# A change to a kernel

A Trainium2 kernel in raw Bass. Each change is traced through the code before it is run; then its result is given, and at the end why.

## The inputs

From the reference program:

~~~python
kernel_name = 'mk_decoder_postln_d1_seqx_r8_f8f59e'
~~~

The reference program's inputs, by name, type and shape:

~~~text
x: float32 [16, 100, 128]
ctx_1024: float32 [16, 1444, 128]
fside_Bx16_0: float32 [16, 16]
L0_attn_g_norm: float32 [128]
L0_attn_w_qkv: float32 [128, 384]
L0_attn_b_qkv: float32 [384]
L0_attn_w_proj: float32 [128, 128]
L0_attn_b_proj: float32 [128]
L0_xattn_ln1_w: float32 [128]
L0_xattn_ln1_b: float32 [128]
L0_xattn_ln2_w: float32 [128]
L0_xattn_ln2_b: float32 [128]
L0_xattn_Wq: float32 [128, 1024]
L0_xattn_Wkv: float32 [128, 2048]
L0_xattn_Wout: float32 [1024, 128]
L0_ffn_w_q: float32 [128, 2048]
L0_ffn_bn_gamma: float32 [2048]
L0_ffn_bn_beta: float32 [2048]
L0_ffn_keys: float32 [8, 32, 2, 128]
L0_ffn_down_embed: float32 [1024, 128]
L0_ffn_up_embed: float32 [1024, 128]
~~~

## The kernel

This version passes the check below. Parts that the changes do not touch are left out, as marked.

~~~python
from contextlib import ExitStack
import concourse.bass as bass
from concourse import mybir
F32 = mybir.dt.float32
F16 = mybir.dt.float16
BF16 = mybir.dt.bfloat16
U32 = mybir.dt.uint32
ALU = mybir.AluOpType
ACT = mybir.ActivationFunctionType
AX_X = mybir.AxisListType.X
P = 128
B, S, D = 16, 100, 128
NT = B * S
G = 4
NG = B // G
T = 1444
TF = T // P
TR = T - TF * P
NTILE = TF + 1
H, DH = 16, 64
# ... lines 21 to 26 left out
ATT_SCALE = LN3 / float(D) ** 0.5
# ... lines 28 to 32 left out
def front(nc, a, m, ps):
    with ExitStack() as ctx:
        def sb(name, shape, dt=F32):
            return ctx.enter_context(nc.sbuf_tensor(name, shape, dt))
# ... lines 37 to 60 left out
        wk_t, wq_t, wv_t, wout = (sb(n, [DH, H, D]) for n in ("wk_t", "wq_t", "wv_t", "wout"))
        wk_d, ksum = sb("wk_d", [D, H, DH]), sb("ksum", [D, H])
        prod = sb("prod", [D, H, D])
        fold_k, fold_v = sb("fold_k", [D, D]), sb("fold_v", [D, D])
        side, kbar = sb("side", [D, B, H]), sb("kbar", [D, H])
        ident, nhalf = m["ident"], m["nhalf"]
        cx = m["context"]
        w2h, sc1, kb, x1 = m["w2h"], m["sc1"], m["kb"], m["x1"]
        qa_hi, qa_lo, ln_hi, ln_lo = m["qa_hi"], m["qa_lo"], m["ln_hi"], m["ln_lo"]
        ld_x = [sem(f"ld_x{c}") for c in range(NG)]
# ... lines 71 to 81 left out
        prod_ps, prod_done, qa_ps, qa_hi_done, qa_lo_done = (sem(n) for n in ("prod_ps", "prod_done", "qa_ps", "qa_hi_done", "qa_lo_done"))
        wvo_ps, wvo_done, w2_ps = sem("wvo_ps"), sem("wvo_done"), sem("w2_ps")
        ksum_done, kb_ps, kbar_done = sem("ksum_done"), sem("kb_ps"), sem("kbar_done")
        block = ctx.enter_context(nc.Block())
        def bank(k, parts, shape):
            names = " ".join("abc"[: len(shape)])
            n = 1
            for s in shape:
                n *= s
            v = ps[0:parts, k, 0:n]
            if len(shape) == 1:
                return v
            return v.rearrange(f"p ({names}) -> p {names}", **dict(zip("abc", shape)))
        def of(c):
            return slice(c * G, (c + 1) * G)
# ... lines 97 to 100 left out
        first, second = Batch(None, 0), Batch(None, 1)
# ... lines 102 to 104 left out
        def _(sp):
            def tokens_in(c):
                sp.dma_start(x_tok[:, of(c), :], a["x"].rearrange("b s d -> s b d")[:, of(c), :]).then_inc(ld_x[c], 16)
# ... lines 108 to 113 left out
            context_load(sp, cx, a, first)
# ... lines 115 to 119 left out
            sp.dma_start(wv_t[:, :, :], a["wv_t"]).then_inc(ld_v, 16)
            sp.dma_start(wout[:, :, :], a["wout_t"]).then_inc(ld_v, 16)
            context_load(sp, cx, a, second)
            sp.dma_start(side[:, :, :].rearrange("p b h -> p (b h)"),
                         a["fside_Bx16_0"].rearrange("b h -> (b h)").rearrange("(a n) -> a n", a=1).to_broadcast([D, B * H])).then_inc(ld_side, 16)
            context_turned(sp, cx, first, 0)
            context_turned(sp, cx, first, 1)
        @block.gpsimd
        def _(pool):
            def tokens_rstd(c):
                pool.wait_ge(square_chain, 3 * c + 3)
                pool.tensor_tensor(out=rr[:, of(c)], in0=ms[:, of(c)], in1=nhalf[0:S, 0:G], op=ALU.pow).then_inc(rr_done, 1)
            def norm_rstd(c):
                pool.wait_ge(stats_chain, 4 * c + 4)
                pool.tensor_tensor(out=rstd2[:, c, :, :].rearrange("s r b -> s (r b)"), in0=var2[:, c, :, :].rearrange("s r b -> s (r b)"),
                                   in1=nhalf[0:S, 0:2 * G], op=ALU.pow).then_inc(rstd_done, 1)
            pool.memset(nhalf[:, :], -0.5).then_inc(const_chain, 1)
# ... lines 137 to 140 left out
            context_init(pool, cx)
# ... lines 142 to 144 left out
            for c in range(NG):
                tokens_rstd(c)
            pool.wait_ge(const_chain, 3)
            pool.wait_ge(ld_w, LD_W)
            pool.tensor_scalar(fold_k[:, :], ident[:, :], w1_col[:, 0:1], None, ALU.mult).then_inc(fold_done, 1)
            pool.wait_ge(fold_done, 1)
            pool.tensor_scalar(fold_k[0:1, 1:D], w1_col[0:1, 0:1].to_broadcast([1, D - 1]), -1.0, None, ALU.mult).then_inc(fold_done, 1)
            pool.memset(fold_k[:, 0:1], 0.0).then_inc(fold_done, 1)
            pool.wait_ge(fold_done, 3)
            pool.tensor_copy(fold_v[:, :], fold_k[:, :]).then_inc(fold_done, 1)
# ... lines 155 to 165 stand in the diff
            def tokens_scaled(c):
                act.wait_ge(rr_done, c + 1)
                for b in range(c * G, (c + 1) * G):
                    ins = act.activation(xr[:, b, :], x_tok[:, b, :], ACT.Identity, scale=rr[:, b:b + 1])
                ins.then_inc(xr_done, 1)
            def hT_out(c):
                act.wait_ge(hT_ps, c + 1)
                act.activation(hT[:, tok(c)], bank(c, D, (G * S,)), ACT.Identity, scale=g_col[:, 0:1]).then_inc(hT_done, 1)
            def v_out(c):
                act.wait_ge(v_ps, c + 1)
                act.activation(v_sb[:, of(c), :], bank(c, S, (G, D)), ACT.Copy).then_inc(v_done, 1)
            def exponents(c):
                act.wait_ge(max_chain, 2 * c + 2)
                for j in range(G):
                    b = c * G + j
                    act.activation(prob[:, b, :], bank(c, S, (G, S))[:, j, :], ACT.Exp, bias=nb[:, b:b + 1],
                                   scale=ATT_SCALE, accum_out=rs[:, b:b + 1]).then_inc(exp_done, 1)
            def probT_out(c):
                act.wait_ge(pT_ps, c + 1)
                act.activation(probT[:, of(c), :], bank(c, S, (G, S)), ACT.Copy).then_inc(pT_done, 1)
            def oT_out(c):
                act.wait_ge(o_ps, c + 1)
                act.activation(oT[:, tok(c)], bank(c, D, (G * S,)), ACT.Identity, bias=b_qkv[:, 2:3]).then_inc(o_done, 1)
            def twice_normed(c):
                act.wait_ge(shift_done, c + 1)
                for j in range(G):
                    ins = act.activation(xn[:, c * G + j, :], z[:, c * G + j, :], ACT.Identity,
                                         bias=shift2[:, c, 1, j:j + 1], scale=rstd2[:, c, 1, j:j + 1])
                ins.then_inc(xn_done, 1)
            def once_normed(c):
                for j in range(G):
                    act.activation(x1[:, c * G + j, :], z[:, c * G + j, :], ACT.Identity,
                                   bias=shift2[:, c, 0, j:j + 1], scale=rstd2[:, c, 0, j:j + 1])
            def queries_hi(c):
                act.wait_ge(ln_done, c + 1)
                act.activation(ln_hi[:, tok(c)], lnT[:, tok(c)], ACT.Copy).then_inc(ln_split, 1)
            def prod_out(k):
                act.wait_ge(prod_ps, k + 1)
                act.activation(prod[:, of(k), :], bank(4 + k, D, (4, D)), ACT.Copy).then_inc(prod_done, 1)
            def qa_hi_out(k):
                act.wait_ge(qa_ps, k + 1)
                act.activation(qa_hi[:, of(k), :], bank(4 + k, D, (4, D)), ACT.Copy, scale=QA).then_inc(qa_hi_done, 1)
            for c in range(NG):
                tokens_scaled(c)
                if c == 0:
                    act.wait_ge(ld_w, LD_W)
# ... lines 212 to 253 stand in the diff
            for k in range(NG):
                act.wait_ge(w2_ps, k + 1)
                act.activation(w2h[:, of(k), 0:D], bank(4 + k, D, (4, D)), ACT.Copy)
        @block.vector
        def _(dve):
            def squares(c):
                dve.wait_ge(ld_x[c], 16)
                if c:
                    dve.wait_ge(square_chain, 3 * c)
                dve.tensor_tensor(out=sq[:, :, :], in0=x_tok[:, of(c), :], in1=x_tok[:, of(c), :], op=ALU.mult).then_inc(square_chain, 1)
                dve.wait_ge(square_chain, 3 * c + 1)
                dve.tensor_reduce(ms[:, of(c)], sq[:, :, :], AX_X, ALU.add).then_inc(square_chain, 1)
                dve.wait_ge(square_chain, 3 * c + 2)
                dve.tensor_scalar(ms[:, of(c)], ms[:, of(c)], 1.0 / D, EPS_RMS, ALU.mult, ALU.add).then_inc(square_chain, 1)
            def doubled(c):
                dve.scalar_tensor_tensor(out=z[:, of(c), :], in0=x_tok[:, of(c), :], scalar=2.0, in1=wide(bp_row[:, :], G),
                                         op0=ALU.mult, op1=ALU.add).then_inc(x2b_done, 1)
            def rotated(c, n):
                dst = (qT, kT)[n]
                dve.wait_ge(qk_ps, 2 * c + n + 1)
                if c or n:
                    dve.wait_ge(qk_done, 2 * c + n)
                dve.scalar_tensor_tensor(out=rot_a[:, :, :], in0=bank(4 + 2 * n, D, (G, S)), scalar=b_qkv[:, n:n + 1],
                                         in1=wide(cos_t, G), op0=ALU.add, op1=ALU.mult).then_inc(rot_done, 1)
                dve.scalar_tensor_tensor(out=rot_b[:, :, :], in0=bank(5 + 2 * n, D, (G, S)), scalar=b_swap[:, n:n + 1],
                                         in1=wide(sin_t, G), op0=ALU.add, op1=ALU.mult).then_inc(rot_done, 1)
                dve.wait_ge(rot_done, 4 * c + 2 * n + 2)
                dve.tensor_tensor(out=dst[:, tok(c)].rearrange("d (a s) -> d a s", a=G),
                                  in0=rot_a[:, :, :], in1=rot_b[:, :, :], op=ALU.add).then_inc(qk_done, 1)
            def maxima(c):
                dve.wait_ge(sc_ps, c + 1)
                dve.tensor_reduce(mx[:, of(c)], bank(c, S, (G, S)), AX_X, ALU.max).then_inc(max_chain, 1)
                dve.wait_ge(max_chain, 2 * c + 1)
                dve.tensor_scalar(nb[:, of(c)], mx[:, of(c)], -ATT_SCALE, None, ALU.mult).then_inc(max_chain, 1)
            def weights(c):
                dve.wait_ge(exp_done, (c + 1) * G)
                dve.reciprocal(rc[:, of(c)], rs[:, of(c)]).then_inc(prob_chain, 1)
                dve.wait_ge(prob_chain, 2 * c + 1)
                dve.tensor_tensor(out=prob[:, of(c), :], in0=prob[:, of(c), :],
                                  in1=rc[:, of(c)].rearrange("s (b a) -> s b a", a=1).to_broadcast([S, G, S]),
                                  op=ALU.mult).then_inc(prob_chain, 1)
            def stats(c):
                dve.wait_ge(y_ps, c + 1)
                dve.wait_ge(x2b_done, c + 1)
                dve.tensor_tensor(out=z[:, of(c), :], in0=bank(c, S, (G, D)), in1=z[:, of(c), :], op=ALU.add).then_inc(stats_chain, 1)
                dve.wait_ge(stats_chain, 4 * c + 1)
                for j in range(G):
                    ins = dve.bn_stats(bst[:, c * G + j, :], z[:, c * G + j, :])
                ins.then_inc(stats_chain, 1)
                dve.wait_ge(stats_chain, 4 * c + 2)
                for j in range(G):
                    ins = dve.bn_aggr(mv[:, c * G + j, :], bst[:, c * G + j, :])
                ins.then_inc(stats_chain, 1)
                dve.wait_ge(stats_chain, 4 * c + 3)
                dve.tensor_scalar(var2[:, c, 0, :], mv[:, of(c), 1], EPS, None, ALU.add)
                dve.tensor_scalar(var2[:, c, 1, :], mv[:, of(c), 1], 1.0 + EPS, EPS * EPS, ALU.mult, ALU.add).then_inc(stats_chain, 1)
            def shifts(c):
                dve.wait_ge(rstd_done, c + 1)
                for r in range(2):
                    ins = dve.scalar_tensor_tensor(out=shift2[:, c, r, :], in0=mv[:, of(c), 0], scalar=-1.0, in1=rstd2[:, c, r, :],
                                                   op0=ALU.mult, op1=ALU.mult)
                ins.then_inc(shift_done, 1)
            def queries_out(c):
                dve.wait_ge(ln_ps, c + 1)
                dve.tensor_scalar(lnT[:, tok(c)], bank(c, D, (G * S,)), w2_col[:, 0:1], b2_col[:, 0:1],
                                  ALU.mult, ALU.add).then_inc(ln_done, 1)
            def queries_lo(c):
                dve.wait_ge(ln_split, c + 1)
                dve.tensor_tensor(out=ln_lo[:, tok(c)], in0=lnT[:, tok(c)], in1=ln_hi[:, tok(c)], op=ALU.subtract)
            def qa_lo_out(k):
                dve.wait_ge(qa_hi_done, k + 1)
                dve.scalar_tensor_tensor(out=qa_lo[:, of(k), :], in0=bank(4 + k, D, (4, D)), scalar=QA, in1=qa_hi[:, of(k), :],
                                         op0=ALU.mult, op1=ALU.subtract).then_inc(qa_lo_done, 1)
# ... lines 327 to 331 left out
            rotated(0, 0)
            rotated(0, 1)
            dve.wait_ge(ld_late, LD_LATE)
            doubled(0)
            doubled(1)
            dve.wait_ge(cx.init_done, 3)
            for part in range(4):
                context_stats(dve, cx, first, part)
# ... lines 340 to 386 stand in the diff
            dve.tensor_tensor(out=kb[:, :, :], in0=side[:, :, :],
                              in1=kbar[:, :].rearrange("d (a h) -> d a h", a=1).to_broadcast([D, B, H]), op=ALU.mult)
        @block.tensor
        def _(pe):
            def turned_x(c):
                pe.wait_ge(xr_done, c + 1)
                for j in range(G):
                    last = pe.transpose(bank(c, D, (G, S))[:, j, :], xr[:, c * G + j, :], ident[0:S, 0:S])
                last.then_inc(hT_ps, 1)
            def queries_keys(c, n):
                pe.wait_ge(hT_done, c + 1)
                if c:
                    pe.wait_ge(qk_done, 2 * (c - 1) + n + 1)
                pe.matmul(bank(4 + 2 * n, D, (G * S,)), w_qkv[:, n * D:(n + 1) * D], hT[:, tok(c)], start=True, stop=True)
                pe.matmul(bank(5 + 2 * n, D, (G * S,)), w_swap[:, n * D:(n + 1) * D], hT[:, tok(c)], start=True, stop=True).then_inc(qk_ps, 1)
            def values(c):
                pe.wait_ge(hT_done, c + 1)
                for j in range(G):
                    b = c * G + j
                    last = pe.matmul(bank(c, S, (G, D))[:, j, :], hT[:, b * S:(b + 1) * S], w_qkv[:, 2 * D:3 * D], start=True, stop=True)
                last.then_inc(v_ps, 1)
            def scores(c):
                pe.wait_ge(qk_done, 2 * (c + 1))
                pe.wait_ge(v_done, c + 1)
                for j in range(G):
                    bs = slice((c * G + j) * S, (c * G + j + 1) * S)
                    last = pe.matmul(bank(c, S, (G, S))[:, j, :], qT[:, bs], kT[:, bs], start=True, stop=True)
                last.then_inc(sc_ps, 1)
            def prob_turned(c):
                pe.wait_ge(prob_chain, 2 * c + 2)
                for j in range(G):
                    last = pe.transpose(bank(c, S, (G, S))[:, j, :], prob[:, c * G + j, :], ident[0:S, 0:S])
                last.then_inc(pT_ps, 1)
            def weighted(c):
                pe.wait_ge(pT_done, c + 1)
                for j in range(G):
                    b = c * G + j
                    last = pe.matmul(bank(c, D, (G, S))[:, j, :], v_sb[:, b, :], probT[:, b, :], start=True, stop=True)
                last.then_inc(o_ps, 1)
            def projected(c):
                pe.wait_ge(o_done, c + 1)
                for j in range(G):
                    b = c * G + j
                    last = pe.matmul(bank(c, S, (G, D))[:, j, :], oT[:, b * S:(b + 1) * S], w_proj[:, :], start=True, stop=True)
                last.then_inc(y_ps, 1)
            def ln_turned(c):
                pe.wait_ge(xn_done, c + 1)
                for j in range(G):
                    last = pe.transpose(bank(c, D, (G, S))[:, j, :], xn[:, c * G + j, :], ident[0:S, 0:S])
                last.then_inc(ln_ps, 1)
            def keys_with_queries(k):
                pe.wait_ge(qk_done, 2 * NG - 1 if k < 2 else 2 * NG)
                for j in range(4):
                    h = 4 * k + j
                    last = pe.matmul(bank(4 + k, D, (4, D))[:, j, :], wk_t[:, h, :], wq_t[:, h, :], start=True, stop=True)
                last.then_inc(prod_ps, 1)
            def keys_folded(k):
                pe.wait_ge(prod_done, k + 1)
# ... lines 445 to 450 stand in the diff
            queries_keys(0, 0)
            turned_x(1)
# ... lines 453 to 504 stand in the diff
            pe.wait_ge(wvo_done, NG)
            for k in range(NG):
                pe.matmul(bank(4 + k, D, (4 * D,)), fold_v[:, :], prod[:, of(k), :].rearrange("d h n -> d (h n)"), start=True, stop=True).then_inc(w2_ps, 1)
class Batch:
    def __init__(self, i, off):
        self.i, self.off = i, off
    def val(self, coef, const):
        v = coef * self.off + const
        return v if self.i is None else self.i * (2 * coef) + v
    def next(self, n=1):
        return Batch(self.i, self.off + n)
    def is_last(self):
        return self.i is None and self.off == B - 1
    @property
    def par(self):
        return self.off % 2
    def index(self):
        return self.val(1, 0)
class Context:
    def __init__(self, sb, sem):
        self.raw = [sb(f"raw{i}", [P, NTILE, D]) for i in range(2)]
        self.cst = sb("cst", [P, NTILE, 6])
        self.cmv = [sb(f"cmv{i}", [P, NTILE, 2]) for i in range(2)]
        self.cve = sb("cve", [P, NTILE])
        self.crs = [sb(f"crs{i}", [P, NTILE]) for i in range(2)]
        self.xh = sb("xh", [P, NTILE, D])
        self.xa_hi = [sb(f"xa_hi{i}", [P, NTILE, D], F16) for i in range(2)]
# ... lines 532 to 538 stand in the diff
        self.ctx_ld = [sem(f"ctx_ld{i}") for i in range(2)]
        self.init_done, self.ctx_stat, self.ctx_rstd, self.xh_done = (sem(n) for n in ("init_done", "ctx_stat", "ctx_rstd", "xh_done"))
        self.xa_hi_done, self.xa_lo_done = sem("xa_hi_done"), sem("xa_lo_done")
        self.xa_mix_done, self.rows_done = sem("xa_mix_done"), sem("rows_done")
        self.pv_done = sem("pv_done")
        self.dve_waited = sem("dve_waited")
def context_init(pool, c):
    pool.memset(c.xh[:, :, :], 1.0).then_inc(c.init_done, 1)
    for i in range(2):
        pool.memset(c.cmv[i][:, :, :], 1.0).then_inc(c.init_done, 1)
# ... lines 549 to 553 left out
def context_load(sp, c, a, bt):
    src = a["ctx_1024"][bass.ds(bt.index(), 1), :, :].rearrange("a t d -> (a t) d")
    sp.dma_start(c.raw[bt.par][:, 0:TF, :],
                 src[0:TF * P, :].rearrange("(p j) d -> p j d", j=TF)).then_inc(c.ctx_ld[bt.par], 16)
    for k in range(COPIES):
        sp.dma_start(c.raw[bt.par][k * TR:(k + 1) * TR, TF, :], src[TF * P:T, :]).then_inc(c.ctx_ld[bt.par], 16)
def context_stats(dve, c, bt, part):
    if part == 0:
        dve.wait_ge(c.ctx_ld[bt.par], bt.val(8 * (1 + COPIES), 16 * (1 + COPIES) - 8 * (1 + COPIES) * bt.par))
        if bt.off >= 2:
            dve.wait_ge(c.xh_done, bt.val(1, -1))
            dve.wait_ge(c.ctx_rstd, bt.val(1, 0))
    if part < 3:
        for n in range(4 * part, 4 * part + 4):
            r = rows_of(n)
            ins = dve.bn_stats(c.cst[0:r, n, :], c.raw[bt.par][0:r, n, :])
        if part == 2:
            ins.then_inc(c.ctx_stat, 1)
    else:
        dve.wait_ge(c.ctx_stat, bt.val(3, 1))
        dve.sem_inc(c.dve_waited, 1)
        for n in range(NTILE):
            r = rows_of(n)
            ins = dve.bn_aggr(c.cmv[bt.par][0:r, n, :], c.cst[0:r, n, :])
        ins.then_inc(c.ctx_stat, 1)
        dve.wait_ge(c.ctx_stat, bt.val(3, 2))
        if bt.off >= 1:
            dve.wait_ge(c.ctx_rstd, bt.val(1, 0))
        dve.tensor_scalar(c.cve[:, :], c.cmv[bt.par][:, :, 1], EPS, None, ALU.add).then_inc(c.ctx_stat, 1)
def context_rstd(pool, c, nhalf, bt):
    pool.wait_ge(c.ctx_stat, bt.val(3, 3))
    if bt.off >= 2:
        pool.wait_ge(c.xh_done, bt.val(1, -1))
    pool.tensor_tensor(out=c.crs[bt.par][:, :], in0=c.cve[:, :], in1=nhalf[:, 0:NTILE], op=ALU.pow).then_inc(c.ctx_rstd, 1)
def context_norm(dve, c, bt, part):
    if part == 0:
        dve.wait_ge(c.ctx_rstd, bt.val(1, 1))
        if bt.off >= 1:
            dve.wait_ge(c.xa_lo_done, bt.val(1, 0))
            dve.wait_ge(c.xa_mix_done, bt.val(1, 0))
    for n in range(4 * part, 4 * part + 4):
        r = rows_of(n)
        ins = dve.tensor_scalar(c.xh[0:r, n, 1:D], c.raw[bt.par][0:r, n, 1:D], c.cmv[bt.par][0:r, n, 0:1],
                                c.crs[bt.par][0:r, n:n + 1], ALU.subtract, ALU.mult)
    if part == 2:
# ... lines 599 to 616 stand in the diff
    sp.dma_start_transpose(dst[bt.par][:, :].rearrange("d (n q) -> d n q", q=P),
                           src[bt.par][:, :, :].rearrange("q n d -> q (n d)")).then_inc(c.xT_ld, 16)
def context_hi(act, c, bt):
    act.wait_ge(c.xh_done, bt.val(1, 1))
    if bt.off >= 2:
        act.wait_ge(c.pv_done, NM * (bt.off - 1))
    act.activation(c.xa_hi[bt.par][:, :, :], c.xh[:, :, :], ACT.Copy).then_inc(c.xa_hi_done, 1)
def context_mix(dve, c, bt):
    dve.wait_ge(c.xa_hi_done, bt.val(1, 1))
    if bt.off >= 2:
        dve.wait_ge(c.pv_done, NM * (bt.off - 1))
    dve.scalar_tensor_tensor(out=c.xa_mix[bt.par][:, :], in0=c.xa_hi[bt.par][:, TF, :], scalar=c.lo_rows[:, 0:1],
                             in1=c.xh[:, TF, :], op0=ALU.mult, op1=ALU.add).then_inc(c.xa_mix_done, 1)
def context_lo(pool, c, bt):
    pool.wait_ge(c.xa_hi_done, bt.val(1, 1))
    if bt.off >= 2:
        pool.wait_ge(c.pv_done, NM * (bt.off - 1))
    pool.tensor_tensor(out=c.xa_lo[bt.par][:, :, :], in0=c.xh[:, :, :], in1=c.xa_hi[bt.par][:, :, :],
                       op=ALU.subtract).then_inc(c.xa_lo_done, 1)
# ... lines 636 to 639 left out
E_BUF, P_BUF, N_BUF = 2, 3, 4
# ... lines 641 to 682 left out
def cross(nc, a, m, ps):
    with ExitStack() as ctx:
        def sb(name, shape, dt=F32):
            return ctx.enter_context(nc.sbuf_tensor(name, shape, dt))
        def sem(name):
            return ctx.enter_context(nc.semaphore(name))
        nhalf = m["nhalf"]
# ... lines 690 to 695 left out
        nmax, bias = sb("nmax", [P, N_BUF]), sb("bias", [P, N_BUF])
# ... lines 697 to 703 left out
        cx = m["context"]
        xa_mix, xT_hi, xT_lo, xT_ld = cx.xa_mix, cx.xT_hi, cx.xT_lo, cx.xT_ld
        xa_hi, xa_lo, xh_done, xa_hi_done, xa_lo_done, pv_done, dve_waited = (
            cx.xa_hi, cx.xa_lo, cx.xh_done, cx.xa_hi_done, cx.xa_lo_done, cx.pv_done, cx.dve_waited)
# ... lines 708 to 723 left out
        def _(sp):
# ... lines 725 to 741 left out
            sp.wait_ge(xh_done, 1)
            context_load(sp, cx, a, Batch(None, 2))
            sp.wait_ge(pad_done, P_BUF)
            for t in range(ALL_TILES):
# ... lines 746 to 748 left out
                if i == 0 and b + 3 < B:
                    sp.wait_ge(xh_done, b + 2)
# ... lines 751 to 756 left out
        def _(pool):
# ... lines 758 to 762 left out
            def queries_lo(b, g):
                cols = slice(g * 4 * S, (g + 1) * 4 * S)
                pool.wait_ge(q_hi_done, 4 * b + g + 1)
                if b >= 2:
                    pool.wait_ge(s_rdy, NM * (b - 1))
                pool.tensor_tensor(out=q_lo[b % 2][:, cols], in0=q32[:, cols], in1=q_hi[b % 2][:, cols],
                                   op=ALU.subtract).then_inc(q_lo_done, 1)
# ... lines 770 to 780 left out
            def y_rstd_pow(b):
                pool.wait_ge(y_norm, 4 * b + 3)
                pool.tensor_tensor(out=yrs[:, :], in0=yve[:, :], in1=nhalf[0:S, 0:1], op=ALU.pow).then_inc(y_rstd, 1)
# ... lines 784 to 788 left out
            for t in range(ALL_TILES + DRAIN):
# ... lines 790 to 795 left out
                for kind, of, g in jobs_of(t):
                    if kind == "q":
                        queries_lo(of, g)
                    elif g == len(Y_SLOTS) - 1:
                        y_rstd_pow(of)
# ... lines 801 to 804 left out
                if i == 8 and b + 2 < B:
                    context_rstd(pool, cx, nhalf, Batch(None, b + 2))
                if i in NORM_SLOTS and b + 2 < B:
                    context_norm(pool, cx, Batch(None, b + 2), NORM_SLOTS.index(i))
                if i == 5 and more:
                    context_lo(pool, cx, Batch(None, b + 1))
        @block.scalar
        def _(act):
            def exponent(t):
# ... lines 814 to 818 left out
                act.activation(e32[t % E_BUF][rows, :], score_banks(t)[rows, 0:T], ACT.Exp,
                               bias=bias[rows, t % N_BUF:t % N_BUF + 1]).then_inc(e_done, 1)
            def high_half(t):
# ... lines 822 to 825 left out
                act.activation(p[t % P_BUF][rows, 0:TF * P], e32[t % E_BUF][rows, 0:TF * P], ACT.Copy).then_inc(hi_done, 1)
# ... lines 827 to 829 left out
                act.activation(p[t % P_BUF][rows, TF * P:TF * P + 2 * TR].rearrange("q (c k) -> q c k", c=2),
                               e32[t % E_BUF][rows, TF * P:T].rearrange("q (c k) -> q c k", c=1).to_broadcast([n, 2, TR]),
                               ACT.Copy).then_inc(again_hi, 1)
            def take_values(t):
# ... lines 834 to 838 left out
                act.activation(uT[:, cols], ps[:, 6, 0:cols.stop - cols.start], ACT.Copy).then_inc(u_done, 1)
            def take_queries(b, g):
# ... lines 841 to 844 left out
                for j in range(4):
                    h = 4 * g + j
                    ins = act.activation(q32[:, h * S:(h + 1) * S], job_bank[:, j * S:(j + 1) * S], ACT.Identity,
                                         bias=kb_cur[:, h:h + 1], scale=sc_cur[:, h:h + 1])
                ins.then_inc(q_taken, 1)
            def queries_hi(b, g):
                cols = slice(g * 4 * S, (g + 1) * 4 * S)
                if b >= 2:
                    act.wait_ge(s_rdy, NM * (b - 1))
                act.wait_ge(q_taken, 4 * b + g + 1)
# ... lines 855 to 861 stand in the diff
                if 0 <= v < ALL_TILES and group_end(v):
                    take_values(v)
                if t < ALL_TILES:
                    exponent(t)
                asked = [j for j in jobs_of(t) if j[0] == "q"]
                for _, of, g in asked:
                    take_queries(of, g)
                if t < ALL_TILES:
                    high_half(t)
                for _, of, g in asked:
                    queries_hi(of, g)
                if i == 4 and b + 1 < B:
                    context_hi(act, cx, Batch(None, b + 1))
        @block.vector
        def _(dve):
            def maximum(t):
# ... lines 878 to 883 left out
                dve.tensor_scalar(bias[rows, k:k + 1], nmax[rows, k:k + 1], HEADROOM, None, ALU.add).then_inc(bias_done, 1)
# ... lines 885 to 912 left out
                    dve.wait_ge(y_taken, len(Y_SLOTS) * (b + 1))
                    dve.bn_stats(yst[:, :], acc[:, :]).then_inc(y_norm, 1)
                    dve.wait_ge(y_norm, 4 * b + 1)
                    dve.sem_inc(dve_waited, 1)
                    dve.bn_aggr(ymv[:, :], yst[:, :]).then_inc(y_norm, 1)
                    dve.wait_ge(y_norm, 4 * b + 2)
                    dve.tensor_scalar(yve[:, :], ymv[:, 1:2], EPS, None, ALU.add).then_inc(y_norm, 1)
            def layer_norm(b):
                dve.wait_ge(y_rstd, b + 1)
                dve.tensor_scalar(x2[:, b, :], acc[:, :], ymv[:, 0:1], yrs[:, 0:1], ALU.subtract, ALU.mult).then_inc(y_norm, 1)
            for t in range(ALL_TILES + DRAIN):
                b, i = divmod(t, NM)
                if t < ALL_TILES:
                    maximum(t)
                if 0 < t <= ALL_TILES and (t - 1) % NM not in POOL_LO:
                    low_half(t - 1)
                for kind, of, g in jobs_of(t):
                    if kind == "Y":
                        take_heads(of, g)
                if i in STAT_SLOTS and b + 2 < B:
                    context_stats(dve, cx, Batch(None, b + 2), STAT_SLOTS.index(i))
                if i == 6 and b + 1 < B:
                    context_mix(dve, cx, Batch(None, b + 1))
# ... lines 936 to 938 left out
        def _(pe):
# ... lines 940 to 957 left out
            def scores(t):
# ... lines 959 to 974 left out
            def values(t):
# ... lines 976 to 981 left out
                if i == 0:
                    pe.wait_ge(cx.xa_mix_done, b + 1)
# ... lines 984 to 1007 left out
def ffn(nc, a, m, ps, out):
    with ExitStack() as ctx, ExitStack() as early:
        def sb(name, shape, dt=F32, until=ctx):
            return until.enter_context(nc.sbuf_tensor(name, shape, dt))
        def sem(name):
            return ctx.enter_context(nc.semaphore(name))
        ident, nhalf, x2, x2sum = m["ident"], m["nhalf"], m["x2"], m["x2sum"]
# ... lines 1015 to 1110 left out
        def _(pool):
# ... lines 1112 to 1127 left out
            for p in range(2):
                pool.wait_ge(var_done, p + 1)
                pool.tensor_tensor(out=vrs[:, key_half(p)], in0=var[:, key_half(p)], in1=nhalf[:, 0:FH], op=ALU.pow).then_inc(vrs_done, 1)
# ... lines 1131 to 1141 left out
            def norm_rstd(i):
                nh, w = step_shape(i)
                pool.wait_ge(z_done, 3 * i + 3)
                pool.tensor_tensor(out=frs[0:w, 0:nh], in0=fve[0:w, 0:nh], in1=nhalf[0:w, 0:nh], op=ALU.pow).then_inc(z_rstd, 1)
# ... lines 1146 to 1154 left out
        def _(act):
            def turned_out(k):
                act.wait_ge(x2T_ps, k + 1)
                act.activation(x2T[:, group(k)], ps[:, 7, 0:G * S], ACT.Copy).then_inc(x2T_done, 1)
            turned_out(0)
            act.wait_ge(cov_ps, 1)
            act.activation(cov[:, :], ps[:, 0, 0:D], ACT.Copy, scale=1.0 / NT).then_inc(cov_done, 1)
            def wide_rows(k):
                es = slice(k * P // 4, (k + 1) * P // 4)
                act.activation(iota_w[:, es, :], iota_f[:, es].rearrange("p (e a) -> p e a", a=1).to_broadcast([P, P // 4, P]),
                               ACT.Copy).then_inc(wide_act, 1)
# ... lines 1166 to 1168 left out
            act.activation(sim_c[0:1, :], ps[0:1, 6, :], ACT.Copy).then_inc(simc_hi, 1)
            def first_out(p):
                act.wait_ge(first_ps, p + 1)
                act.activation(simb[:, :, key_half(p), :].rearrange("s a n k -> s a (n k)"),
                               ps[:, 2 * p:2 * p + 2, 0:HALF_SIM], ACT.Copy).then_inc(first_done, 1)
            def weights_out(p):
                act.wait_ge(simw_ps, p + 1)
                act.activation(sim_w[:, sim_half(p)], ps[:, 4 + p, 0:HALF_SIM], ACT.Copy).then_inc(simw_done, 1)
# ... lines 1177 to 1179 left out
            act.activation(sim_c[64:65, :], c_part[0:1, 1, :], ACT.Copy).then_inc(simc_done, 1)
# ... lines 1181 to 1186 left out
            def sims_out(i):
# ... lines 1188 to 1190 left out
                act.activation(simb[0:w, 0:nh, :, :].rearrange("s a n k -> s a (n k)"), ps[0:w, 0:nh, :], ACT.Copy).then_inc(sim_done, 1)
# ... lines 1192 to 1199 left out
            def picks(i):
                nh, w = step_shape(i)
                act.wait_ge(pick, 7 * i + 1)
                act.activation(idxw[0:w, 0:nh * NB, :, :],
                               idxf[0:w, 0:nh, :, :].rearrange("s a n (j c) -> s (a n) j c", c=1).to_broadcast([w, nh * NB, K8, K8]),
                               ACT.Copy).then_inc(wide_idx, 1)
            def last_norm(i):
# ... lines 1207 to 1210 left out
                for hf in range(nh):
                    ins = act.activation(ost[0:w, hf, :], ps[0:w, 7, hf * D:(hf + 1) * D], ACT.Identity,
                                         bias=fnm[0:w, hf:hf + 1], scale=frs[0:w, hf:hf + 1])
                ins.then_inc(o_done, 1)
            for i in range(NSTEP):
# ... lines 1216 to 1229 left out
                act.activation(rT[0:j, 0:w], ps[0:j, 4, 0:w], ACT.Copy).then_inc(selT_done, 1)
                act.activation(cT[0:j, 0:w], ps[0:j, 4, P:P + w], ACT.Identity, bias=off8[0:j, 0:1]).then_inc(selT_done, 1)
                act.activation(w_hi[0:j, 0:w], ps[0:j, 4, 2 * P:2 * P + w], ACT.Copy).then_inc(selT_done, 1)
# ... lines 1233 to 1459 left out
        def _(pe):
# ... lines 1461 to 1508 left out
            def sims(i):
                nh, w = step_shape(i)
                if i == 1:
                    pe.wait_ge(xcT_done, NG)
# ... lines 1513 to 1578 left out
def decoder(nc, a, out):
    with ExitStack() as whole, ExitStack() as part:
        def sb(name, shape, dt=F32, until=whole):
            return until.enter_context(nc.sbuf_tensor(name, shape, dt))
# ... lines 1583 to 1593 left out
        m["context"] = Context(lambda name, shape, dt=F32: sb(name, shape, dt, part), lambda name: whole.enter_context(nc.semaphore(name)))
# ... lines 1595 to 1636 left out
~~~

## The check

Each version is built for the chip and then run in the instruction-level simulator with its race detector on. The run must end, and the outputs must be finite and agree with the reference within bounds. A version can fail by a data race, a semaphore race, a deadlock, NaN or inf, wrong values, a read of memory that it has not written, or a refusal by the build. The simulator fills memory that was never written with NaN and refuses most reads of bytes that still belong to an earlier tile.

## Change 1, to the kernel above

~~~diff
--- before.py
+++ after.py
@@ -155,11 +155,11 @@
             pool.wait_ge(fold_done, 4)
             pool.tensor_copy(fold_v[:, 0:1], b1_col[:, 0:1]).then_inc(fold_done, 1)
             context_rstd(pool, cx, nhalf, first)
+            context_lo(pool, cx, first)
             norm_rstd(0)
-            context_lo(pool, cx, first)
             norm_rstd(1)
+            context_rstd(pool, cx, nhalf, second)
             norm_rstd(2)
-            context_rstd(pool, cx, nhalf, second)
             norm_rstd(3)
         @block.scalar
         def _(act):
@@ -212,42 +212,47 @@
                 hT_out(c)
             v_out(0)
             exponents(0)
+            v_out(1)
             probT_out(0)
-            v_out(1)
             oT_out(0)
-            context_norm_act(act, cx, first)
+            context_norm_act(act, cx, first, 0)
             exponents(1)
+            context_norm_act(act, cx, first, 1)
+            v_out(2)
+            probT_out(1)
+            oT_out(1)
+            context_norm_act(act, cx, first, 2)
+            exponents(2)
+            context_hi(act, cx, first)
+            v_out(3)
+            probT_out(2)
+            oT_out(2)
             twice_normed(0)
-            context_hi(act, cx, first)
-            probT_out(1)
-            v_out(2)
-            oT_out(1)
+            exponents(3)
             once_normed(0)
-            exponents(2)
-            twice_normed(1)
-            queries_hi(0)
-            probT_out(2)
-            v_out(3)
-            oT_out(2)
-            once_normed(1)
-            exponents(3)
             prod_out(0)
             prod_out(1)
-            twice_normed(2)
-            queries_hi(1)
             probT_out(3)
+            queries_hi(0)
+            twice_normed(1)
             prod_out(2)
             oT_out(3)
             prod_out(3)
-            for k in range(NG):
-                qa_hi_out(k)
+            once_normed(1)
+            qa_hi_out(0)
+            qa_hi_out(1)
+            queries_hi(1)
+            twice_normed(2)
+            qa_hi_out(2)
+            qa_hi_out(3)
+            act.wait_ge(wvo_ps, 1)
+            act.activation(prod[:, of(0), :], bank(4, D, (4, D)), ACT.Copy).then_inc(wvo_done, 1)
             queries_hi(2)
             twice_normed(3)
-            for k in range(2):
-                act.wait_ge(wvo_ps, k + 1)
-                act.activation(prod[:, of(k), :], bank(4 + k, D, (4, D)), ACT.Copy).then_inc(wvo_done, 1)
+            act.wait_ge(wvo_ps, 2)
+            act.activation(prod[:, of(1), :], bank(5, D, (4, D)), ACT.Copy).then_inc(wvo_done, 1)
+            once_normed(2)
             queries_hi(3)
-            once_normed(2)
             once_normed(3)
             act.wait_ge(kb_ps, 1)
             act.activation(kbar[:, :], bank(0, D, (H,)), ACT.Copy, scale=DH ** -0.5).then_inc(kbar_done, 1)
@@ -340,47 +345,48 @@
             maxima(0)
             rotated(1, 0)
             weights(0)
+            rotated(1, 1)
             context_shift(dve, cx, first)
-            rotated(1, 1)
             doubled(2)
             doubled(3)
-            stats(0)
             maxima(1)
             rotated(2, 0)
-            shifts(0)
             weights(1)
             rotated(2, 1)
-            queries_out(0)
-            stats(1)
+            stats(0)
             maxima(2)
             rotated(3, 0)
-            shifts(1)
             weights(2)
             rotated(3, 1)
+            shifts(0)
+            stats(1)
+            maxima(3)
+            context_mix(dve, cx, first)
+            queries_out(0)
+            weights(3)
+            shifts(1)
+            stats(2)
             queries_lo(0)
             queries_out(1)
-            context_mix(dve, cx, first)
-            stats(2)
-            maxima(3)
             dve.wait_ge(ld_k, LD_K)
             dve.tensor_reduce(ksum[:, :], wk_d[:, :, :], AX_X, ALU.add).then_inc(ksum_done, 1)
             shifts(2)
-            weights(3)
+            qa_lo_out(0)
             queries_lo(1)
+            stats(3)
+            qa_lo_out(1)
             queries_out(2)
-            stats(3)
+            qa_lo_out(2)
+            shifts(3)
+            qa_lo_out(3)
+            queries_lo(2)
             for part in range(4):
                 context_stats(dve, cx, second, part)
-            for k in range(NG):
-                qa_lo_out(k)
-            shifts(3)
-            queries_lo(2)
             for k in range(2, NG):
                 dve.wait_ge(wvo_ps, k + 1)
                 dve.tensor_copy(prod[:, of(k), :], bank(4 + k, D, (4, D))).then_inc(wvo_done, 1)
             queries_out(3)
             queries_lo(3)
-            context_shift(dve, cx, second)
             dve.wait_ge(ld_side, 16)
             dve.tensor_scalar(sc1[:, :, :], side[:, :, :], 1.0, 1.0 / QA_SCALE, ALU.add, ALU.mult)
             dve.wait_ge(kbar_done, 1)
@@ -445,6 +451,11 @@
                 for j in range(4):
                     last = pe.matmul(bank(4 + k, D, (4, D))[:, j, :], prod[:, 4 * k + j, :], fold_k[:, :], start=True, stop=True)
                 last.then_inc(qa_ps, 1)
+            def values_with_out(k):
+                pe.wait_ge(qa_lo_done, k + 1)
+                for j in range(4):
+                    last = pe.matmul(bank(4 + k, D, (4, D))[:, j, :], wv_t[:, 4 * k + j, :], wout[:, 4 * k + j, :], start=True, stop=True)
+                last.then_inc(wvo_ps, 1)
             pe.wait_ge(const_chain, 3)
             turned_x(0)
             pe.wait_ge(ld_w, LD_W)
@@ -453,52 +464,49 @@
             queries_keys(0, 1)
             turned_x(2)
             values(0)
+            turned_x(3)
             queries_keys(1, 0)
-            turned_x(3)
             scores(0)
             queries_keys(1, 1)
             values(1)
             prob_turned(0)
+            queries_keys(2, 0)
             weighted(0)
-            queries_keys(2, 0)
+            scores(1)
             pe.wait_ge(ld_late, LD_LATE)
             projected(0)
-            scores(1)
             queries_keys(2, 1)
             values(2)
             prob_turned(1)
-            ln_turned(0)
+            queries_keys(3, 0)
             weighted(1)
-            queries_keys(3, 0)
+            scores(2)
             projected(1)
-            scores(2)
             queries_keys(3, 1)
             values(3)
             prob_turned(2)
-            ln_turned(1)
-            weighted(2)
             pe.wait_ge(ld_k, LD_K)
             keys_with_queries(0)
-            projected(2)
+            weighted(2)
             scores(3)
             keys_with_queries(1)
+            projected(2)
+            ln_turned(0)
             keys_with_queries(2)
+            prob_turned(3)
             keys_with_queries(3)
-            prob_turned(3)
-            ln_turned(2)
+            weighted(3)
+            ln_turned(1)
             pe.wait_ge(fold_done, 5)
             keys_folded(0)
-            weighted(3)
+            projected(3)
             keys_folded(1)
             keys_folded(2)
-            projected(3)
             keys_folded(3)
+            ln_turned(2)
             pe.wait_ge(ld_v, LD_V)
             for k in range(NG):
-                pe.wait_ge(qa_lo_done, k + 1)
-                for j in range(4):
-                    last = pe.matmul(bank(4 + k, D, (4, D))[:, j, :], wv_t[:, 4 * k + j, :], wout[:, 4 * k + j, :], start=True, stop=True)
-                last.then_inc(wvo_ps, 1)
+                values_with_out(k)
             ln_turned(3)
             pe.wait_ge(ksum_done, 1)
             pe.matmul(bank(0, D, (H,)), fold_k[:, :], ksum[:, :], start=True, stop=True).then_inc(kb_ps, 1)
@@ -532,7 +540,7 @@
         self.xa_lo = [sb(f"xa_lo{i}", [P, NTILE, D], F16) for i in range(2)]
         self.xa_mix = [sb(f"xa_mix{i}", [P, D], F16) for i in range(2)]
         self.lo_rows = sb("lo_rows", [P, 1])
-        self.crn = [sb(f"crn{i}", [P, NTILE]) for i in range(2)]
+        self.crn = sb("crn", [P, NTILE])
         self.xT_hi = [sb(f"xT_hi{i}", [D, PW], F16) for i in range(2)]
         self.xT_lo = [sb(f"xT_lo{i}", [D, PW], F16) for i in range(2)]
         self.crn_done, self.xT_ld = sem("crn_done"), sem("xT_ld")
@@ -599,18 +607,17 @@
         ins.then_inc(c.xh_done, 1)
 def context_shift(dve, c, bt):
     dve.wait_ge(c.ctx_rstd, bt.val(1, 1))
-    dve.scalar_tensor_tensor(out=c.crn[bt.par][:, :], in0=c.cmv[bt.par][:, :, 0], scalar=-1.0, in1=c.crs[bt.par][:, :],
+    dve.scalar_tensor_tensor(out=c.crn[:, :], in0=c.cmv[bt.par][:, :, 0], scalar=-1.0, in1=c.crs[bt.par][:, :],
                              op0=ALU.mult, op1=ALU.mult).then_inc(c.crn_done, 1)
-def context_norm_act(act, c, bt):
-    act.wait_ge(c.crn_done, bt.val(1, 1))
-    if bt.off >= 1:
-        act.wait_ge(c.xa_lo_done, bt.val(1, 0))
-        act.wait_ge(c.xa_mix_done, bt.val(1, 0))
-    for n in range(NTILE):
+def context_norm_act(act, c, bt, part):
+    if part == 0:
+        act.wait_ge(c.crn_done, bt.val(1, 1))
+    for n in range(4 * part, 4 * part + 4):
         r = rows_of(n)
         ins = act.activation(c.xh[0:r, n, 1:D], c.raw[bt.par][0:r, n, 1:D], ACT.Identity,
-                             bias=c.crn[bt.par][0:r, n:n + 1], scale=c.crs[bt.par][0:r, n:n + 1])
-    ins.then_inc(c.xh_done, 1)
+                             bias=c.crn[0:r, n:n + 1], scale=c.crs[bt.par][0:r, n:n + 1])
+    if part == 2:
+        ins.then_inc(c.xh_done, 1)
 def context_turned(sp, c, bt, half):
     sp.wait_ge((c.xa_hi_done, c.xa_lo_done)[half], bt.val(1, 1))
     dst, src = ((c.xT_hi, c.xa_hi), (c.xT_lo, c.xa_lo))[half]
@@ -855,7 +862,6 @@
                 act.activation(q_hi[b % 2][:, cols], q32[:, cols], ACT.Copy).then_inc(q_hi_done, 1)
             take_queries(0, 0)
             queries_hi(0, 0)
-            context_norm_act(act, cx, Batch(None, 1))
             for t in range(ALL_TILES + DRAIN):
                 b, i = divmod(t, NM)
                 v = t - LAG
~~~

### Trace

1. Hunks in order.
- Pool tail of `front`: `context_lo(first)` moves before `norm_rstd(0)`; `context_rstd(second)` moves from after `norm_rstd(2)` to before it. Semaphores: ctx_stat, ctx_rstd, rstd_done, xa_lo_done.
- ACT of `front`: reordered; `context_norm_act` is cut into three parts; `wvo_ps` copies are unrolled for k=0,1. Banks 0-7, prod, xh.
- DVE of `front`: `stats`, `shifts`, `queries_*`, `qa_lo_out` and `context_stats(second)` are reordered; `context_shift(second)` is removed.
- PE: `values_with_out(k)` becomes a function, and the other calls are reordered.
- `Context`: `crn` becomes one buffer instead of two.
- `context_shift`/`context_norm_act`: single `crn`, parts of 4 rows, and the `off >= 1` waits are dropped.
- `cross` ACT: `context_norm_act(act, cx, Batch(None, 1))` is removed.

2. Pool tail. The new order is `context_rstd(first)`, `context_lo(first)`, `norm_rstd(0)`, `norm_rstd(1)`, `context_rstd(second)`, `norm_rstd(2)`, `norm_rstd(3)`. Does `context_lo(first)` before `norm_rstd(0)` close a loop? It waits `xa_hi_done` for 1, from ACT's `context_hi(first)`, which now follows `exponents(2)`. That needs `max_chain` at 6, from `maxima(2)`. On DVE `maxima(2)` stands before `shifts(0)`, the first consumer of `rstd_done`. No loop here.

3. Does `context_rstd(second)` before `norm_rstd(2)` close one? Its first line is `pool.wait_ge(c.ctx_stat, bt.val(3, 3))`. With `i` None and `off` 1, `val` gives 3*1+3 = 6. For the first batch `context_stats` raises ctx_stat by 1 in part 2 and by 2 in part 3, reaching 3. Values 4, 5 and 6 come from `context_stats(dve, cx, second, part)`.

4. Where does DVE issue the second batch's stats? The new order is `shifts(1)`, `stats(2)`, `queries_lo(0)`, `queries_out(1)`, the `ksum` reduce, `shifts(2)`, `qa_lo_out(0)`, `queries_lo(1)`, `stats(3)`, `qa_lo_out(1)`, `queries_out(2)`, `qa_lo_out(2)`, `shifts(3)`, `qa_lo_out(3)`, `queries_lo(2)`, then `context_stats(second)`. So `shifts(2)` stands ahead of the stats.
`shifts(2)` opens with `dve.wait_ge(rstd_done, c + 1)`, a wait for 3. The third increment of rstd_done is in `norm_rstd(2)`, at `.then_inc(rstd_done, 1)`. On Pool that call follows `context_rstd(second)`.

5. The cycle: Pool is held at ctx_stat >= 6 with ctx_stat at 3. DVE is held at rstd_done >= 3 with rstd_done at 2. Each needed increment sits behind the other engine's blocked wait. The Trainium skill's architecture page says that each engine has its own instruction stream and that engines synchronise through semaphores, so a blocked wait holds what follows it in that stream. In the passing order `context_rstd(second)` followed `norm_rstd(2)`, and DVE issued `context_stats(second)` after `shifts(2)` but before `shifts(3)`, so the pair met in turn. The other printed `norm_rstd` calls cannot supply the missing increment: `norm_rstd` is called once per c, c = 0 and 1 have given their two, and `norm_rstd(3)` also follows `context_rstd(second)`. The new cycle holds on every schedule.

6. Could a data race be met before this? PE and ACT are walked up to the stop.
- PE: `turned_x(3)` writes bank 3 while `queries_keys(1, *)` writes 4-7; they are separate banks. `queries_keys(2, 0)` waits qk_done 3, given by `rotated(1, 0)`, the last reader of banks 4 and 5. `scores(1)` waits v_done 2, so `v_out(1)` has emptied bank 1.
- `keys_with_queries(0)` waits qk_done 7, after `rotated(3, 0)` read banks 4 and 5; k=2,3 wait 8. `prob_turned(3)` in bank 3 waits prob_chain 8, which follows the exponents that read it.
- `keys_folded(k)` overwrites bank 4+k only after prod_done k+1. It writes bank 4+k and `qa_hi_out`/`qa_lo_out` read it; `values_with_out(k)` waits qa_lo_done k+1, which itself follows qa_hi_done k+1.
- `z`: `once_normed(0)` reads z and shift2 on ACT after `twice_normed(0)`, whose shift_done wait covers both r rows.

7. Are the split norm's operands ordered? Part 0 waits `crn_done` for 1; parts 1 and 2 follow on the same queue and read the same `crn` and `crs[0]`. With NTILE = 1444//128 + 1 = 12, three parts of 4 cover n = 0 to 11. `ins.then_inc(c.xh_done, 1)` sits only in part 2, and ScalarE's queue is stated as strict FIFO. `context_hi(first)` waits xh_done 1. The single `crn` is written once, as the only remaining printed `context_shift` is for `first`. This closes.

8. Does the front's ACT/PE walk reach the cycle without an earlier stop? `exponents(1)` needs `scores(1)`, which follows `weighted(0)`, which needs `probT_out(0)`, earlier on ACT. `twice_normed(0)` needs `shifts(0)`, which needs `norm_rstd(0)` after `context_lo(first)`; step 2 supplies it. `exponents(3)` needs `maxima(3)`, after `stats(1)` with y_ps 2 from `projected(1)`. `shifts(1)` needs `norm_rstd(1)`, with `stats(1)` done. `stats(2)` needs `projected(2)`, which needs `oT_out(2)`. `queries_lo(0)` needs `queries_hi(0)`, after `probT_out(3)`, from `prob_turned(3)` after `weights(3)`. `queries_out(1)` needs `ln_turned(1)` and so `twice_normed(1)`, after `shifts(1)`. DVE then arrives at `shifts(2)` and stops.

9. `cross`, batch 1. The removed call was the printed writer of xh for batch 1. `context_hi(Batch 1)` waits xh_done 2, and xh_done stands at 1 after the front. The next printed normaliser is `context_norm(pool, ..., Batch(None, b + 2), ...)`. For b=0 that is batch 2, whose part 0 waits xa_lo_done 2 and xa_mix_done 2. Both depend on xa_hi_done 2, from the blocked `context_hi`. Pool lines 784 to 804 are partly left out, but they are unchanged, and a second norm of batch 1 there would have doubled the passing version's xh_done count. This is a second cycle, in a later phase.

10. Weighing. The Pool/DVE cycle in `front` (ctx_stat 6 against rstd_done 3) is certain and is met first; the missing batch 1 norm would stop `cross` as well. The printed waits on the way to `shifts(2)` show no race or bad operand. The forecast is a deadlock.

Verdict before the run: it deadlocks (chance of passing: 2 in 100).

### Result

The version deadlocked.

~~~text
DeadlockException: Deadlock detected!
simulate(): machine quiescent with 32 timeline(s) still parked — deadlock:
  core 0 I-124: parked on SemWait { wait: SyncWait { sync_type: semaphore, id: 105, ant_name: Some("ctx_stat"), wait_mode: sem_ge_imm, wait_value: Some(6), wait_reg: None }, receive_overhead_ns: 35 }
  core 0 I-254: parked on SemWait { wait: SyncWait { sync_type: semaphore, id: 147, ant_name: Some("shift_done"), wait_mode: sem_ge_imm, wait_value: Some(3), wait_reg: None }, receive_overhead_ns: 8 }
[cut]
~~~

## Trying a fix

Steps 3 to 5: the printed ctx_stat wait for 6 is Pool's `context_rstd(second)`; the shift_done wait for 3 is ACT's `twice_normed(2)`, starved by it. The message is cut. Step 9's missing batch 1 norm needs mending too; Pool's `context_norm` supplies it without `crn`.

~~~diff
--- before.py
+++ after.py
@@ -159,7 +159,9 @@
             norm_rstd(0)
             norm_rstd(1)
-            context_rstd(pool, cx, nhalf, second)
             norm_rstd(2)
             norm_rstd(3)
+            context_rstd(pool, cx, nhalf, second)
+            for part in range(3):
+                context_norm(pool, cx, second, part)
         @block.scalar
         def _(act):
~~~

`shifts(2)` and `shifts(3)` now get their rstd_done counts before Pool asks for ctx_stat 6. The Pool norm waits ctx_rstd 2, xa_lo_done 1 and xa_mix_done 1, so batch 0's readers of `xh` are finished, and it raises xh_done to 2 for `context_hi` in `cross`. The second increment is ordered after the first. The remaining risk is an ordering fault in the reordered front or in left-out lines that the deadlock hid. Chance of passing: 86 in 100.

The patched version passed the check.

The run confirms that both cycles are gone in the simulator; the patched version was not run on a chip. Neither half was run alone, so the need for the Pool norm rests on step 9's reading of partly left-out lines. The patch cures the fault. It gives up the early place of `context_rstd(second)`. The change's DVE order puts `shifts(3)` ahead of `context_stats(second)` as well, so the call has to follow `norm_rstd(3)` too. Putting it back at its old place, between `norm_rstd(2)` and `norm_rstd(3)`, would leave Pool at ctx_stat 6 and DVE at rstd_done 4. The single `crn` and the removed ACT norm stay.

## Why change 1 failed

Rule, from the code and the architecture page that step 5 names: each engine runs its own stream, so an increment queued behind a wait that needs it never comes. In the starting kernel `norm_rstd(2)` preceded `context_rstd(second)`, and the stats stood between `shifts(2)` and `shifts(3)`. A chip would hang too. For batch 1, `context_norm_act` in `cross` gave the second xh_done increment.

The trace in hindsight. The forecast was right. Steps 3 to 5 decided it: their counts hold when recounted.

Step 9 partly rested on left-out Pool lines and inferred that they hold no norm of batch 1. Its cycle was not reached in the failing version, which stops earlier; the patched version supplies that norm on Pool and passes, which agrees with the step but does not test it alone. The failing run agrees with step 8 that the front reaches the cycle. It cannot show the absence of a race beyond the stop; the patched version's run reported none.

To carry over. When calls are reordered on several engines at once, check for every wait whose place against other calls has changed, or whose increments have moved, that those increments do not stand, directly or through further engines, behind a wait fed by what follows it in its own stream. When a producing call is removed, as with the batch 1 norm, name who raises its semaphore instead.
